# A change to a kernel

A Trainium2 kernel in raw Bass. Each change is traced through the code before it is run; then its result is given, and at the end why.

## The inputs

The reference program's inputs, by name, type and shape:

~~~text
L0_attn_a_x: float32 [4, 512, 128]
L0_attn_a_q_w: float32 [16, 64, 128]
L0_attn_a_q_b: float32 [16, 1, 64]
L0_attn_a_k_w: float32 [16, 64, 128]
L0_attn_a_k_b: float32 [16, 1, 64]
L0_attn_a_v_w: float32 [16, 64, 128]
L0_attn_a_v_b: float32 [16, 1, 64]
L0_attn_a_l_w: float32 [128, 1024]
L0_attn_a_l_b: float32 [1, 128]
L0_attn_b_w_attn: float32 [384, 128]
L0_attn_b_w_proj: float32 [128, 128]
L0_ffn_Wr: float32 [128, 16]
L0_ffn_Wg: float32 [16, 128, 64]
L0_ffn_Wu: float32 [16, 128, 64]
L0_ffn_Wd: float32 [16, 64, 128]
L0_ffn_Sg: float32 [128, 128]
L0_ffn_Su: float32 [128, 128]
L0_ffn_Sd: float32 [128, 128]
L1_attn_a_slope_rate: float32 [8, 1, 1]
L1_attn_a_qkvu_w: float32 [512, 128]
L1_attn_a_qkvu_b: float32 [512]
L1_attn_a_out_w: float32 [128, 128]
L1_attn_a_out_b: float32 [128]
L1_attn_a_theta: float32 [8, 1, 16]
L1_attn_b_w_norm_in: float32 [128]
L1_attn_b_w_norm_out: float32 [128]
L1_attn_b_router_w1: float32 [128, 64]
L1_attn_b_router_w2: float32 [64, 3]
L1_attn_b_router_b2: float32 [3]
L1_attn_b_ttt_w1: float32 [128, 32]
L1_attn_b_ttt_b1: float32 [32]
L1_attn_b_ttt_w2: float32 [32, 32]
L1_attn_b_ttt_b2: float32 [32]
L1_attn_b_lambdas: float32 [8]
L1_attn_b_slr_wq1: float32 [128, 32]
L1_attn_b_slr_wq2: float32 [128, 32]
L1_attn_b_slr_wk1: float32 [128, 32]
L1_attn_b_slr_wk2: float32 [128, 32]
L1_attn_b_slr_wv: float32 [128, 32]
L1_attn_b_slr_wo: float32 [32, 128]
L1_attn_b_slr_lam: float32 []
L1_attn_b_landmarks: float32 [64, 128]
L1_attn_b_mix_w: float32 [256, 128]
L1_attn_b_bus_compress: float32 [128, 128]
L1_attn_b_bus_expand: float32 [128, 128]
L1_attn_b_bus_publish: float32 [128, 128]
L1_ffn_W1: float32 [512, 128]
L1_ffn_b1: float32 [512]
L1_ffn_W2: float32 [128, 512]
L1_ffn_b2: float32 [128]
L2_attn_a_Wq: float32 [128, 128]
L2_attn_a_bq: float32 [128]
L2_attn_a_Wk: float32 [128, 128]
L2_attn_a_bk: float32 [128]
L2_attn_a_Wv: float32 [128, 128]
L2_attn_a_bv: float32 [128]
L2_attn_a_Wo: float32 [128, 128]
L2_attn_a_bo: float32 [128]
L2_attn_a_beta: float32 [1]
L2_attn_b_in_proj_w: float32 [512, 128]
L2_attn_b_conv_w: float32 [256, 4]
L2_attn_b_conv_b: float32 [256]
L2_attn_b_x_proj_w: float32 [96, 256]
L2_attn_b_dt_proj_w: float32 [256, 64]
L2_attn_b_dt_proj_b: float32 [256]
L2_attn_b_A_log: float32 [256, 16]
L2_attn_b_D: float32 [256]
L2_attn_b_out_proj_w: float32 [128, 256]
L2_ffn_gate_w: float32 [8, 128]
L2_ffn_gate_b: float32 [8]
L2_ffn_w1: float32 [8, 128, 176]
L2_ffn_b1: float32 [8, 176]
L2_ffn_w3: float32 [8, 128, 176]
L2_ffn_b3: float32 [8, 176]
L2_ffn_w2: float32 [8, 176, 128]
L2_ffn_b2: float32 [8, 128]
L2_ffn_sw1: float32 [128, 176]
L2_ffn_sb1: float32 [176]
L2_ffn_sw3: float32 [128, 176]
L2_ffn_sb3: float32 [176]
L2_ffn_sw2: float32 [176, 128]
L2_ffn_sb2: float32 [128]
L3_attn_a_qkv_w: float32 [128, 384]
L3_attn_a_qkv_b: float32 [384]
L3_attn_a_out_w: float32 [128, 128]
L3_attn_a_out_b: float32 [128]
L3_attn_b_in_proj_w: float32 [128, 512]
L3_attn_b_conv_w: float32 [256, 1, 4]
L3_attn_b_conv_b: float32 [256]
L3_attn_b_x_proj_w: float32 [256, 96]
L3_attn_b_dt_proj_w: float32 [64, 256]
L3_attn_b_dt_proj_b: float32 [256]
L3_attn_b_A_log: float32 [256, 16]
L3_attn_b_D_param: float32 [256]
L3_attn_b_out_proj_w: float32 [256, 128]
L3_ffn_wf: float32 [128, 128]
L3_ffn_uf: float32 [128, 128]
L3_ffn_bf: float32 [128]
L3_ffn_wi: float32 [128, 128]
L3_ffn_ui: float32 [128, 128]
L3_ffn_bi: float32 [128]
L3_ffn_wc: float32 [128, 128]
L3_ffn_uc: float32 [128, 128]
L3_ffn_bc: float32 [128]
L3_ffn_wo: float32 [128, 128]
L3_ffn_uo: float32 [128, 128]
L3_ffn_bo: float32 [128]
L3_ffn_in_c: float32 [128]
~~~

## The kernel

This version passes the check below. Parts that the changes do not touch are left out, as marked.

~~~python
from contextlib import ExitStack
import numpy as np
import concourse.bass as bass
from concourse import mybir
F32 = mybir.dt.float32
BF16 = mybir.dt.bfloat16
ALU = mybir.AluOpType
ACT = mybir.ActivationFunctionType
AX = mybir.AxisListType
B, S, D = 4, 512, 128
P = 128
TT = S // P
# ... lines 13 to 17 left out
        self.sem, self.per = sem, per
    def at(self, b, k):
        return b * self.per + k
# ... lines 21 to 52 left out
    def w(self, group, name, lo=0, hi=None):
        at, rows, width = self.columns[group][name]
        hi = width if hi is None else hi
        return self.weights[group][0:rows, at + lo:at + hi]
    def all_rows(self, group, name):
        at, _, width = self.columns[group][name]
# ... lines 59 to 63 left out
def normalise(nc, core, name):
    L = Layer(nc, name, core, [],
              centred=B,
              square=B,
              kept=B,
              var=B,
              eps=B,
              rstd=B,
# ... lines 72 to 74 left out
    with L.ctx:
        centred, square = L.sb("centred", [P, B, S]), L.sb("square", [P, B, S])
        small = L.sb("small", [P, 2, B, TT])
        diag = L.sb("diag", [P, B, TT, P])
# ... lines 79 to 90 left out
                        pe.wait_ge(L["square"].sem, L["square"].at(0, b + 1))
# ... lines 92 to 94 left out
                        mm.then_inc(L["var"].sem, 1)
                    b = step - 3
                    if b >= 0:
                        pe.wait_ge(L["diag"].sem, L["diag"].at(0, b + 1))
                        pe.wait_ge(L["kept"].sem, L["kept"].at(0, b + 1))
                        pe.matmul(banks[:, b, :], core.w("const", "ones"), diag[:, b, :, :], start=True, stop=True)\
                            .then_inc(L["spread"].sem, 1)
# ... lines 102 to 105 left out
                    act.activation(square[:, b, :], banks[:, b, :], ACT.Square).then_inc(L["square"].sem, 1)
# ... lines 107 to 111 left out
                        dve.wait_ge(L["square"].sem, L["square"].at(0, b + 1))
# ... lines 113 to 115 left out
                        dve.wait_ge(L["var"].sem, L["var"].at(0, b + 1))
                        dve.tensor_scalar(small[:, 0, b, :], ps_var[:, b, 0:TT], LN_EPS, None, ALU.add)\
                            .then_inc(L["eps"].sem, 1)
                    b = step - 2
                    if 0 <= b < B:
                        dve.wait_ge(L["rstd"].sem, L["rstd"].at(0, b + 1))
                        dve.tensor_tensor(diag[:, b, :, :], eye.unsqueeze(1).to_broadcast([P, TT, P]),
                                          small[:, 1, b, :].unsqueeze(2).to_broadcast([P, TT, P]), ALU.mult)\
                            .then_inc(L["diag"].sem, 1)
# ... lines 125 to 127 left out
                        dve.wait_ge(L["spread"].sem, L["spread"].at(0, b + 1))
# ... lines 129 to 133 left out
                    pool.wait_ge(L["eps"].sem, L["eps"].at(0, b + 1))
                    pool.tensor_tensor(small[:, 1, b, :], small[:, 0, b, :], core.w("const", "minus_half", 0, TT), ALU.pow)\
                        .then_inc(L["rstd"].sem, 1)
    L.close()
class NextNorm:
# ... lines 139 to 142 left out
        self.L, self.banks, self.steps, self.last = L, banks, steps, last
# ... lines 144 to 160 left out
    def centre(self, pe, b):
        L, n = self.L, b - self.first
        if not self.last:
            pe.wait_ge(L["done"].sem, L["done"].at(0, self.steps * (b + 1)))
        pe.wait_ge(self.xn.sem, self.xn.at(0, self.free(b)))
        pe.matmul(self.bank(b), L.core.w("const", "centre"), L.core.x[:, b * S:(b + 1) * S], start=True, stop=True,
                  skip_group_check=True).then_inc(self.centred.sem, 1)
    def square(self, act, b):
        n = b - self.first
        act.wait_ge(self.centred.sem, self.centred.at(0, n + 1))
        act.wait_ge(self.var_in.sem, self.var_in.at(0, n))
        act.activation(self.square_sb[:, :], self.bank(b), ACT.Square).then_inc(self.squared.sem, 1)
    def keep(self, dve, b):
        n = b - self.first
        dve.wait_ge(self.squared.sem, self.squared.at(0, n + 1))
        dve.wait_ge(self.xn.sem, self.xn.at(0, self.free(b)))
        dve.tensor_copy(self.kept[:, (b - self.first) % len(self.banks), :], self.bank(b)).then_inc(self.copied.sem, 1)
    def var(self, pe, b):
        n = b - self.first
        pe.wait_ge(self.squared.sem, self.squared.at(0, n + 1))
        pe.wait_ge(self.copied.sem, self.copied.at(0, n + 1))
        for t in range(TT):
            mm = pe.matmul(self.bank(b)[:, t:t + 1], self.square_sb[:, t * P:(t + 1) * P],
                           self.L.core.w("const", "mean", 0, 1), start=True, stop=True, skip_group_check=True)
        mm.then_inc(self.var_in.sem, 1)
    def eps(self, dve, b):
        n = b - self.first
        dve.wait_ge(self.var_in.sem, self.var_in.at(0, n + 1))
        dve.wait_ge(self.powered.sem, self.powered.at(0, n))
        dve.tensor_scalar(self.small[:, 0, :], self.bank(b)[:, 0:TT], LN_EPS, None, ALU.add).then_inc(self.eps_in.sem, 1)
    def rstd(self, pool, b):
        n = b - self.first
        pool.wait_ge(self.eps_in.sem, self.eps_in.at(0, n + 1))
        pool.wait_ge(self.diag_in.sem, self.diag_in.at(0, n))
        pool.tensor_tensor(self.small[:, 1, :], self.small[:, 0, :], self.L.core.w("const", "minus_half", 0, TT), ALU.pow)\
            .then_inc(self.powered.sem, 1)
    def diag(self, dve, b):
        n = b - self.first
        dve.wait_ge(self.powered.sem, self.powered.at(0, n + 1))
        dve.wait_ge(self.spread_in.sem, self.spread_in.at(0, n))
        dve.tensor_tensor(self.diag_sb[:, :, :], self.L.core.w("const", "eye").unsqueeze(1).to_broadcast([P, TT, P]),
                          self.small[:, 1, :].unsqueeze(2).to_broadcast([P, TT, P]), ALU.mult)\
            .then_inc(self.diag_in.sem, 1)
    def spread(self, pe, b):
        n = b - self.first
        pe.wait_ge(self.diag_in.sem, self.diag_in.at(0, n + 1))
        pe.wait_ge(self.eps_in.sem, self.eps_in.at(0, n + 1))
        pe.matmul(self.bank(b), self.L.core.w("const", "ones"), self.diag_sb[:, :, :], start=True, stop=True,
                  skip_group_check=True).then_inc(self.spread_in.sem, 1)
    def scale(self, dve, b):
        n = b - self.first
        dve.wait_ge(self.copied.sem, self.copied.at(0, n + 1))
        dve.wait_ge(self.spread_in.sem, self.spread_in.at(0, n + 1))
        dve.tensor_tensor(self.L.core.xn[:, b * S:(b + 1) * S], self.kept[:, (b - self.first) % len(self.banks), :], self.bank(b), ALU.mult)\
            .then_inc(self.xn.sem, 1)
HEADS, HD = 16, 64
def query_softmax_attention(nc, core, name, inner):
# ... lines 218 to 221 left out
    L = Layer(nc, name, core, ["mha"], **NextNorm.SIGNALS,
              v_ps=2 * TT * B, v_sb=2 * TT * B, qk_ps=2 * GROUPS, qk_sb=2 * GROUPS,
              scores=STEPS, top=STEPS, shift=STEPS, probs=2 * STEPS, inverse=STEPS, vs=STEPS,
              ctx_ps=STEPS, ctx_sb=GROUPS, joined=GROUPS, done=GROUPS)
    with L.ctx:
        w = lambda n, lo, hi: core.w("mha", n, lo, hi)
        scale = float(HD) ** -0.5
# ... lines 229 to 235 left out
        ps_ctx, misc, last = L.ps("ps_ctx", [P, S]), L.ps("misc", [P, 2, S]), L.ps("last", [P, S])
        nx = NextNorm(L, last[:, :], steps=PAIRS)
# ... lines 238 to 460 left out
    L = Layer(nc, name, core, [group], **NextNorm.SIGNALS, **NextNorm.LAST,
              logits=1, route=23, expd=1, turned=1, parts_in=1, weights=B, weights_in=B,
              up=N, first=N, product=N, silu=N, spread=B * routed, hidden=B * routed, down=N, added=B, cast=4, done=B)
# ... lines 464 to 481 left out
        nx = NextNorm(L, aux[:, :])
        late = NextNorm(L, out[:, 0, :], last=True)
# ... lines 484 to 498 left out
                pe.wait_ge(L["in_xn"].sem, L["in_xn"].at(0, 1))
# ... lines 500 to 508 left out
                pe.wait_ge(L["in_xn"].sem, L["in_xn"].at(0, 1))
# ... lines 510 to 525 left out
        def spread(pe, n):
            b, m = tile_of(n)
            pe.wait_ge(L["parts_in"].sem, L["parts_in"].at(0, 1))
            pe.wait_ge(L["hidden"].sem, L["hidden"].at(0, routed_before(n)))
            pe.matmul(psc[:, :], pick16[:, m * P:(m + 1) * P], part_rows[:, b * S:(b + 1) * S], start=True, stop=True)\
                .then_inc(L["spread"].sem, 1)
# ... lines 532 to 585 left out
            dve.wait_ge(L["spread"].sem, L["spread"].at(0, routed_before(n) + 1))
# ... lines 587 to 778 left out
KJ, KG = 4, 4
KEPT, RECENT = 391, 64
DROPPED = S - KEPT
# ... lines 782 to 790 left out
def keep_attention(nc, core, name, inner, last_in):
# ... lines 792 to 794 left out
    L = Layer(nc, name, core, ["keep", "bitffn"], **NextNorm.SIGNALS, **NextNorm.LAST, eye16=1, later16=1, blank=3, rowsum=2, total=1, gamma=2, scaled=2, rounded=2, clipped=2, ones_first=1, ones_rows=2 * B - 1, v_one=1,
              front=2 * B, high=2 * B, rest=2 * B, mid=2 * B, low=2 * B, loaded=16 * 24 * B,
              s1=B * SPB, top1=B * SPB, exp1=B * KJ * 16, fold1=B * KJ, sum1=B * KJ * 2, total1=B * KJ * 2, inv1=B * KJ * TT, hits=B * KJ * TT,
              choice=2 * ROUNDS + 13, masked0=64, masked1=64, masked2=64, masked3=64,
              s2=SLOTS, top2=SLOTS, lower=4 * B * KT, rows=B * KT, q2=B * KT,
              st=2 * SLOTS, exp2=2 * SLOTS, av=PAIRS, c_sb=B * KJ, c_turn=B * KJ, c_inv=B * KJ, c_out=B * KJ,
              pv=B, v=B, o_turn=B, o_sb=B, projected=B, done=B)
    with L.ctx:
        w = lambda n, *a: core.w("keep", n, *a)
        scale = float(KHD) ** -0.5
# ... lines 805 to 809 left out
        shared = L.sb("shared", [P, 3 * KG * S])
# ... lines 811 to 827 left out
        nx = NextNorm(L, ring[:, 0, :], buffers=(rest[:, 0:1, :], rest[:, 1, :], fold[:, :, :]))
        late = NextNorm(L, ring[:, 5, :], last=True, buffers=(outs_t[:, :].unsqueeze(1), c_sb[:, :], fold[:, :, :]))
        probs1, at = {}, 0
# ... lines 831 to 855 left out
                pe.wait_ge(L["in_xn"].sem, L["in_xn"].at(0, 1))
            pe.matmul(aux[:, :], w(("wq", "wk")[i]), core.xn[:, b * S:(b + 1) * S], start=True, stop=True)\
                .then_inc(L["front"].sem, 1)
        def high_part(act, b, i):
            n = 2 * b + i
            act.wait_ge(L["front"].sem, L["front"].at(0, n + 1))
# ... lines 862 to 923 left out
                pe.wait_ge(L["in_xn"].sem, L["in_xn"].at(0, 1))
# ... lines 925 to 1002 left out
        def choose(dve):
# ... lines 1004 to 1015 left out
            last = best[:, (DROPPED - 1) % 8:(DROPPED - 1) % 8 + 1]
# ... lines 1017 to 1169 left out
                pe.wait_ge(L["in_xn"].sem, L["in_xn"].at(0, 1))
# ... lines 1171 to 1376 left out
LH, LHD = 8, 16
FG = 2
HG = LH // FG
LROWS = 32
def linear_attention(nc, core, name, inner, last_in):
    L = Layer(nc, name, core, ["light"], **NextNorm.SIGNALS, **NextNorm.LAST, masks=LH, growth=1, blank=2, angle=16, table=FG,
# ... lines 1383 to 1385 left out
              var=B, eps=B, rstd=B, diag=B, spread=B, scaled=B, projected=B, done=B)
    with L.ctx:
# ... lines 1388 to 1398 left out
        state = L.sb("state", [P, 2, FG, TT, HG * LHD])
        energy = L.sb("energy", [P, LH, S])
        square, gated = L.sb("square", [P, S]), L.sb("gated", [P, S])
        sums, diag = L.sb("sums", [P, 2, TT]), L.sb("diag", [P, TT, P])
        front = L.ps("front", [P, 2, S])
        heads = L.ps("heads", [P, HG, S])
        mix, last = L.ps("mix", [P, S]), L.ps("last", [P, S])
        nx, late = NextNorm(L, last[:, :]), NextNorm(L, last[:, :], last=True)
# ... lines 1407 to 1418 left out
                pe.wait_ge(L["in_xn"].sem, L["in_xn"].at(0, 1))
# ... lines 1420 to 1424 left out
                    pe.wait_ge(L["state"].sem, L["state"].at(0, b))
# ... lines 1426 to 1468 left out
            pe.wait_ge(L["state"].sem, L["state"].at(0, b + 1))
# ... lines 1470 to 1484 left out
            pe.wait_ge(L["square"].sem, L["square"].at(0, b + 1))
# ... lines 1486 to 1489 left out
            mm.then_inc(L["var"].sem, 1)
        def spread_rstd(pe, b):
            pe.wait_ge(L["diag"].sem, L["diag"].at(0, b + 1))
            pe.wait_ge(L["eps"].sem, L["eps"].at(0, b + 1))
            pe.matmul(mix[:, :], core.w("const", "ones"), diag[:, :, :], start=True, stop=True, skip_group_check=True)\
                .then_inc(L["spread"].sem, 1)
# ... lines 1496 to 1499 left out
                pe.wait_ge(L["in_xn"].sem, L["in_xn"].at(0, 1))
# ... lines 1501 to 1522 left out
            act.wait_ge(L["var"].sem, L["var"].at(0, b))
            act.activation(square[:, :], mix[:, :], ACT.Square).then_inc(L["square"].sem, 1)
# ... lines 1525 to 1571 left out
                .then_inc(L["state"].sem, 1)
        def gate(dve, b):
            dve.wait_ge(L["square"].sem, L["square"].at(0, b + 1))
# ... lines 1575 to 1578 left out
            dve.wait_ge(L["var"].sem, L["var"].at(0, b + 1))
            dve.wait_ge(L["rstd"].sem, L["rstd"].at(0, b))
            dve.tensor_scalar(sums[:, 0, :], mix[:, 0:TT], 1e-6, None, ALU.add).then_inc(L["eps"].sem, 1)
        def make_diag(dve, b):
            dve.wait_ge(L["rstd"].sem, L["rstd"].at(0, b + 1))
            dve.wait_ge(L["spread"].sem, L["spread"].at(0, b))
            dve.tensor_tensor(diag[:, :, :], eye.unsqueeze(1).to_broadcast([P, TT, P]),
                              sums[:, 1, :].unsqueeze(2).to_broadcast([P, TT, P]), ALU.mult).then_inc(L["diag"].sem, 1)
        def scale_gated(dve, b):
            dve.wait_ge(L["spread"].sem, L["spread"].at(0, b + 1))
# ... lines 1589 to 1841 left out
def landmark_layer(nc, core, name, inner, last_in):
# ... lines 1843 to 1851 left out
    with L.ctx:
# ... lines 1853 to 1877 left out
        drive = (joined, mix)
# ... lines 1879 to 2407 left out
def pair_attention(nc, core, name, inner, last_in):
# ... lines 2409 to 2411 left out
    with L.ctx:
# ... lines 2413 to 2428 left out
        def project(pe, b):
            if b == 0:
                pe.wait_ge(L["prep"].sem, L["prep"].at(0, 4))
            if b == B - 1 and last_in:
                pe.wait_ge(L["in_xn"].sem, L["in_xn"].at(0, 1))
# ... lines 2434 to 2449 left out
        def project_out(pe, b):
            if b == 0 and last_in:
                pe.wait_ge(L["in_xn"].sem, L["in_xn"].at(0, 1))
# ... lines 2453 to 2509 left out
        with nc.Block() as block:
# ... lines 2511 to 2534 left out
            def _(act):
                act.activation(col[:, 0, 2:3], w("beta"), ACT.Exp).then_inc(L["expb"].sem, 1)
# ... lines 2537 to 2600 left out
def cell(nc, core, name, last_in):
    L = Layer(nc, name, core, ["cell"], **NextNorm.LAST, start=1, gates=3 * B, opened=3 * B, kept=B, new=B, state=B,
              first=B, answer=B, answered=B, done=B)
    with L.ctx:
# ... lines 2605 to 2612 left out
        def from_input(pe, b):
            if b >= 2:
                pe.wait_ge(L["opened"].sem, L["opened"].at(0, 3 * (b - 1)))
            if b == B - 1 and last_in:
                pe.wait_ge(L["in_xn"].sem, L["in_xn"].at(0, 1))
            for j, m in enumerate(("wf", "wi", "wc")):
                pe.matmul(ps[:, b % 2, j, :], w(m), xn(b), start=True, stop=False)
        def from_state(pe, b):
            pe.wait_ge(L["start"].sem, L["start"].at(0, 1))
            pe.wait_ge(L["state"].sem, L["state"].at(0, b))
            for j, m in enumerate(("uf", "ui", "uc")):
                pe.matmul(ps[:, b % 2, j, :], w(m), c[:, :], start=False, stop=True).then_inc(L["gates"].sem, 1)
        def answer_input(pe, b):
            if last_in:
                pe.wait_ge(L["in_xn"].sem, L["in_xn"].at(0, 1))
            pe.wait_ge(L["answered"].sem, L["answered"].at(0, max(b - 1, 0)))
            pe.matmul(out[:, b % 2, :], w("wo"), xn(b), start=True, stop=False).then_inc(L["first"].sem, 1)
        def answer_state(pe, b):
            pe.wait_ge(L["state"].sem, L["state"].at(0, B))
            pe.matmul(out[:, b % 2, :], w("uo"), c[:, :], start=False, stop=True).then_inc(L["answer"].sem, 1)
        with nc.Block() as block:
# ... lines 2634 to 2657 left out
            def _(act):
# ... lines 2659 to 2669 left out
                for b in range(B):
                    act.wait_ge(L["answer"].sem, L["answer"].at(0, b + 1))
                    act.wait_ge(L["done"].sem, L["done"].at(0, max(b - 1, 0)))
                    if b == 0:
                        act.wait_ge(L["state"].sem, L["state"].at(0, B))
# ... lines 2675 to 2677 left out
            def _(dve):
                dve.tensor_copy(c[:, :], w("in_c").to_broadcast([P, S])).then_inc(L["start"].sem, 1)
# ... lines 2680 to 2682 left out
                for b in range(B):
                    dve.wait_ge(L["opened"].sem, L["opened"].at(0, 3 * b + 1))
                    dve.wait_ge(L["start"].sem, L["start"].at(0, 1))
                    dve.wait_ge(L["state"].sem, L["state"].at(0, b))
# ... lines 2687 to 2691 left out
                    dve.tensor_tensor(c[:, :], ig[:, :], h[:, 0, :], ALU.add).then_inc(L["state"].sem, 1)
# ... lines 2693 to 2700 left out
            def _(pool):
                if last_in:
                    late.rstd(pool, B - 1)
    L.close()
DI, NS, CONV, RANK = 256, 16, 4, 64
CT = DI // P
def state_space(nc, core, name, g, inner, last_in):
    PAIRS = B * NS
    RING = 3
    L = Layer(nc, name, core, [g], **NextNorm.SIGNALS, **NextNorm.LAST, consts=1, a_exp=1, a_neg=1, taps=CT,
              skip_diag=CT,
              xps=CT, xraw=1, u=CT, zps=CT, zraw=CT, zs=CT,
# ... lines 2713 to 2719 stand in the diff
        w = lambda n, *at: core.w(g, n, *at)
        w_taps = L.sb("w_taps", [P, CONV, DI])
        skip_diag = L.sb("skip_diag", [P, CT, P])
        zs, delta = (L.sb(n, [P, 2, CT, S]) for n in ("zs", "delta"))
        u, du = (L.sb(n, [P, CT, S]) for n in ("u", "du"))
# ... lines 2725 to 2729 left out
        spread16 = L.sb("spread16", [3 * R, NS, P], BF16)
        scratch = nc.dram_tensor(f"{name}_rows", (B, NS * S), F32, kind="Internal").ap()
        a = L.sb("a", [P, CT, NS])
        bsb = L.sb("bsb", [P, RING, 2, S])
        drive = L.sb("drive", [P, RING, CT, S])
        state, read = (L.sb(n, [P, 2, CT, S]) for n in ("state", "read"))
        y = L.sb("y", [P, CT, S])
        positive = L.sb("positive", [P, CT, S])
        decay, py = L.ps("decay", [P, 2, CT, S]), L.ps("py", [P, CT, S])
# ... lines 2739 to 2745 stand in the diff
        def pre_bank(b, t):
            return decay[:, 0, 0, :] if b == 0 and t == 0 else front[:, :]
        def z_bank(b, t):
            return front[:, :] if b else decay[:, 1, t, :]
        def project_z(pe, b, t):
# ... lines 2751 to 2762 stand in the diff
                .then_inc(L["zps"].sem, 1)
        def project_x(pe, b, t, taps):
            if taps[0] == 0 and b == 1 and t == 0:
# ... lines 2766 to 2772 stand in the diff
                pe.wait_ge(L["in_xn"].sem, L["in_xn"].at(0, 1))
            ps = x_bank(b, t)
            for back in taps:
# ... lines 2776 to 2780 left out
        def project_low(pe, b):
            pe.wait_ge(L["u"].sem, L["u"].at(b, CT))
            for t in range(CT):
                mm = pe.matmul(front[:, :], w("w_x", t * P, (t + 1) * P), u[:, t, :],
                               start=t == 0, stop=t == CT - 1)
            mm.then_inc(L["low"].sem, 1)
        def project_delta(pe, b, t):
            pe.wait_ge(L["low_sb"].sem, L["low_sb"].at(b, 1))
            if b and t:
                pe.wait_ge(L["soft_abs"].sem, L["soft_abs"].at(b, t))
                pe.wait_ge(L["soft_pos"].sem, L["soft_pos"].at(b, t))
            pe.matmul(pre_bank(b, t), core.all_rows(g, "w_dt")[P - RANK:, t * P:(t + 1) * P], low[P - RANK:, :],
                      start=True, stop=True).then_inc(L["pre"].sem, 1)
        def project_out(pe, b):
            pe.wait_ge(L["gated"].sem, L["gated"].at(b, CT))
            if b + 2 < B:
                pe.wait_ge(L["soft_abs"].sem, L["soft_abs"].at(b + 2, CT))
                pe.wait_ge(L["soft_pos"].sem, L["soft_pos"].at(b + 2, CT))
# ... lines 2799 to 2805 left out
        def spread_c(pe, k):
            b, n = divmod(k, NS)
            if n == 0:
                pe.wait_ge(L["split"].sem, L["split"].at(b, 5))
            if k:
                pe.wait_ge(L["read"].sem, L["read"].at(0, k))
            pe.matmul(pc[:, :], spread16[:, n, :], parts[:, b % 2, :], start=True, stop=True)\
                .then_inc(L["rows_c"].sem, 1)
        def add_skip(pe, b, t):
# ... lines 2815 to 2820 stand in the diff
            pe.wait_ge(L["read"].sem, L["read"].at(0, k + 1))
            for t in range(CT):
                mm = pe.matmul(py[:, t, :], eye, read[:, k % 2, t, :], start=False, stop=k % NS == NS - 1,
                               skip_group_check=True)
            mm.then_inc(L["summed"].sem, 1)
        def between(pe, b, n):
            if b + 1 < B:
                if n < 4:
# ... lines 2829 to 2852 stand in the diff
                if n == 5:
                    nx.spread(pe, 0)
                if n == 7:
                    project_out(pe, b - 1)
                if n == 8:
                    pe.wait_ge(L["done"].sem, L["done"].at(b - 1, 1))
                    nx.centre(pe, 1)
                if n == 9:
                    nx.var(pe, 1)
                if n == 11:
                    nx.spread(pe, 1)
                if n == 12:
                    nx.centre(pe, 2)
                if n == 13:
                    nx.var(pe, 2)
                if n == 15:
                    nx.spread(pe, 2)
        def raw_z(act, b, t):
            act.wait_ge(L["zps"].sem, L["zps"].at(b, t + 1))
            if b >= 2:
                act.wait_ge(L["gated"].sem, L["gated"].at(b - 2, t + 1))
            act.activation(zs[:, b % 2, t, :], front[:, :], ACT.Copy).then_inc(L["zraw"].sem, 1)
        def raw_x(act, b):
            act.wait_ge(L["xps"].sem, L["xps"].at(b, 1))
            act.wait_ge(L["du"].sem, L["du"].at(b - 1, CT))
# ... lines 2878 to 2889 stand in the diff
                act.wait_ge(L["du"].sem, L["du"].at(b - 1, CT))
                act.wait_ge(L["summed"].sem, L["summed"].at(b - 1, 1))
            if b and t == 0:
                act.wait_ge(L["xraw"].sem, L["xraw"].at(b - 1, 1))
                act.activation(u[:, 0, :], u[:, 0, :], ACT.Silu).then_inc(L["u"].sem, 1)
            else:
                act.activation(u[:, t, :], x_bank(b, t), ACT.Silu, bias=w("conv_b", t, t + 1)).then_inc(L["u"].sem, 1)
        def magnitude(act, b, t):
            act.wait_ge(L["pre"].sem, L["pre"].at(b, t + 1))
            if b >= 2:
                act.wait_ge(L["decay"].sem, L["decay"].at(b - 1, 0))
            act.activation(delta[:, b % 2, t, :], pre_bank(b, t), ACT.Abs, bias=w("dt_b", t, t + 1))\
                .then_inc(L["soft_abs"].sem, 1)
        def positive_part(act, b, t):
            act.wait_ge(L["pre"].sem, L["pre"].at(b, t + 1))
            if b:
                act.wait_ge(L["delta"].sem, L["delta"].at(b - 1, t + 1))
            act.activation(positive[:, t, :], pre_bank(b, t), ACT.Relu, bias=w("dt_b", t, t + 1))\
                .then_inc(L["soft_pos"].sem, 1)
        def soft_exp(act, b, t):
            act.wait_ge(L["soft_abs"].sem, L["soft_abs"].at(b, t + 1))
# ... lines 2911 to 2923 left out
        def decays(act, k, t):
            b, n = divmod(k, NS)
            if n == 0:
                act.wait_ge(L["delta"].sem, L["delta"].at(b, t + 1))
            if k >= 2:
                act.wait_ge(L["state"].sem, L["state"].at(0, k - 1))
            act.activation(decay[:, k % 2, t, 1:], delta[:, b % 2, t, 1:], ACT.Exp, scale=a[:, t, n:n + 1])\
                .then_inc(L["decay"].sem, 1)
# ... lines 2932 to 2946 left out
        def add_positive(dve, b, t):
            dve.wait_ge(L["soft_log"].sem, L["soft_log"].at(b, t + 1))
            dve.wait_ge(L["soft_pos"].sem, L["soft_pos"].at(b, t + 1))
            dve.tensor_tensor(delta[:, b % 2, t, :], delta[:, b % 2, t, :], positive[:, t, :], ALU.add)\
# ... lines 2951 to 2957 stand in the diff
                                   decay[:, k % 2, :, :].rearrange("p t s -> p (t s)"),
                                   drive[:, k % RING, :, :].rearrange("p t s -> p (t s)"), 0.0,
                                   ALU.mult, ALU.add).then_inc(L["state"].sem, 1)
        def read_out(dve, k):
            dve.wait_ge(L["state"].sem, L["state"].at(0, k + 1))
            dve.wait_ge(L["rows_c"].sem, L["rows_c"].at(0, k + 1))
            if k >= 2:
                dve.wait_ge(L["summed"].sem, L["summed"].at(0, k - 1))
            dve.tensor_tensor(read[:, k % 2, :, :], state[:, k % 2, :, :],
                              pc[:, :].unsqueeze(1).to_broadcast([P, CT, S]), ALU.mult).then_inc(L["read"].sem, 1)
        def gate(dve, b):
            for t in range(CT):
                dve.wait_ge(L["summed"].sem, L["summed"].at(b, NS))
                dve.wait_ge(L["zs"].sem, L["zs"].at(b, t + 1))
                if b:
                    dve.wait_ge(L["projected"].sem, L["projected"].at(b - 1, 1))
                dve.tensor_tensor(y[:, t, :], py[:, t, :], zs[:, b % 2, t, :], ALU.mult).then_inc(L["gated"].sem, 1)
        def finish(dve, b):
            dve.wait_ge(L["projected"].sem, L["projected"].at(b, 1))
            dve.tensor_tensor(core.batch(b), front[:, :], core.batch(b), ALU.add).then_inc(L["done"].sem, 1)
# ... lines 2978 to 2989 stand in the diff
                spread_c(pe, 0)
                for t in range(CT):
# ... lines 2992 to 3004 stand in the diff
                    nx.var(pe, B - 1)
# ... lines 3006 to 3022 stand in the diff
                act.wait_ge(L["zeroed"].sem, L["zeroed"].at(0, 1))
                for k in range(PAIRS):
                    b, n = divmod(k, NS)
                    ahead = b + 1 < B
                    decays(act, k, 0)
                    decays(act, k, 1)
# ... lines 3029 to 3053 stand in the diff
                        nx.square(act, (n - 4) // 5)
                if inner == B:
                    nx.square(act, B - 1)
            @block.vector
            def _(dve):
                for t in range(CT):
                    dve.tensor_tensor(w_taps[:, :, t * P:(t + 1) * P],
                                      w("w_in", t * P, (t + 1) * P).unsqueeze(1).to_broadcast([P, CONV, P]),
                                      w("conv_rows").rearrange("p (i c) -> p i c", i=CONV)[:, :, t * P:(t + 1) * P], ALU.mult)\
                        .then_inc(L["taps"].sem, 1)
# ... lines 3064 to 3075 stand in the diff
                dve.tensor_scalar(a[:, :, :], a[:, :, :], -1.0, None, ALU.mult).then_inc(L["a_neg"].sem, 1)
                for t in range(CT):
# ... lines 3078 to 3084 stand in the diff
                    if k:
                        read_out(dve, k - 1)
# ... lines 3087 to 3107 stand in the diff
                        if n == 5:
                            nx.eps(dve, 0)
                        if n == 6:
# ... lines 3111 to 3115 left out
                        if n == 10:
                            nx.keep(dve, 1)
                        if n == 11:
                            nx.eps(dve, 1)
# ... lines 3120 to 3125 left out
                        if n == 15:
                            nx.eps(dve, 2)
# ... lines 3128 to 3132 left out
                if inner == B:
                    nx.keep(dve, B - 1)
                    nx.eps(dve, B - 1)
# ... lines 3136 to 3138 left out
            def _(sync):
                for b in range(B):
                    sync.wait_ge(L["low_sb"].sem, L["low_sb"].at(b, 1))
                    sync.dma_start(scratch[b].rearrange("(n s) -> n s", s=S), low[0:NS, :]).then_inc(L["rows_out"].sem, 16)
                    sync.wait_ge(L["rows_out"].sem, L["rows_out"].at(b, 16))
# ... lines 3144 to 3164 stand in the diff
                    pool.wait_ge(L[f"bsb{k // 2 % RING}"].sem, L[f"bsb{k // 2 % RING}"].at(k // 2 // RING, 16))
                    if k >= RING:
                        pool.wait_ge(L["state"].sem, L["state"].at(0, k - RING + 1))
# ... lines 3168 to 3175 stand in the diff
                if inner == B:
                    nx.rstd(pool, B - 1)
    L.close()
# ... lines 3179 to 3181 left out
VARIANTS = 4
def elu_attention(nc, core, name, inner, last_in):
    L = Layer(nc, name, core, ["elu"], **NextNorm.SIGNALS, **NextNorm.LAST, blank=3,
              pq=B, pk=B, relu=2 * B, expo=2 * B, feats=2 * B, variant=B, pv=B, v=B, kturn=B, ktok=B,
              states=B, state=(TT - 1) * B, energy=VARIANTS * B, masked=4 * VARIANTS * B, mixed=VARIANTS * B,
              c_sb=VARIANTS * B, c_turn=VARIANTS * B, norm=2 * VARIANTS * B, outs=VARIANTS * B,
              turned=B, outs_sb=B, projected=B, done=B)
    with L.ctx:
# ... lines 3190 to 3195 left out
        state = L.sb("state", [P, 2, TT - 1, VARIANTS, P])
# ... lines 3197 to 3202 left out
        pmix, last = L.ps("mix", [P, S]), L.ps("last", [P, S])
# ... lines 3204 to 3209 left out
        def project_q(pe, b):
            if b == B - 1 and last_in:
                pe.wait_ge(L["in_xn"].sem, L["in_xn"].at(0, 1))
            if b:
                pe.wait_ge(L["state"].sem, L["state"].at(0, (TT - 1) * b))
# ... lines 3215 to 3251 left out
        def mix(pe, b, j):
            n = VARIANTS * b + j
            if j == 0:
                pe.wait_ge(L["state"].sem, L["state"].at(0, (TT - 1) * (b + 1)))
# ... lines 3256 to 3288 left out
        def project_out(pe, b):
            pe.wait_ge(L["outs_sb"].sem, L["outs_sb"].at(0, b + 1))
            pe.wait_ge(L["nx_xn"].sem, L["nx_xn"].at(0, b))
            if b == 0 and last_in:
                pe.wait_ge(L["in_xn"].sem, L["in_xn"].at(0, 1))
            pe.matmul(last[:, :], w("wo"), outs_t[:, :], start=True, stop=True, skip_group_check=True)\
                .then_inc(L["projected"].sem, 1)
        def expand(act, b, i):
# ... lines 3297 to 3302 left out
            act.activation(expo[:, i, :], front[:, i, :], ACT.Exp, bias=w(bias)).then_inc(L["expo"].sem, 1)
# ... lines 3304 to 3334 left out
        def take_states(dve, b):
            by_head = lambda m: m.rearrange("p (r j e) -> p r j e", r=4, j=VARIANTS)
            for t in range(1, TT):
# ... lines 3338 to 3341 left out
                dve.tensor_tensor(state[:, b % 2, t - 1, :, :].rearrange("p j (r w) -> p r j w", r=4)[:, :, :, 0:EW],
                                  by_head(front[:, 0, at:at + EH * EW]), by_head(core.w("const", "block16")),
                                  ALU.mult).then_inc(L["state"].sem, 1)
# ... lines 3345 to 3746 left out
~~~

## The check

Each version is built for the chip and then run in the instruction-level simulator with its race detector on. The run must end, and the outputs must be finite and agree with the reference within bounds. A version can fail by a data race, a semaphore race, a deadlock, NaN or inf, wrong values, a read of memory that it has not written, or a refusal by the build. The simulator fills memory that was never written with NaN and refuses most reads of bytes that still belong to an earlier tile.

## Change 1, to the kernel above

~~~diff
--- before.py
+++ after.py
@@ -2713,7 +2713,7 @@
               low=1, low_sb=1, split=5,
               pre=CT, soft_abs=CT, soft_exp=CT, soft_log=CT, soft_pos=CT, delta=CT, du=CT,
               rows_out=16, bsb0=16, bsb1=16, bsb2=16, rows_c=NS, zeroed=1,
-              decay=2 * NS, drive=NS, state=NS, read=NS, summed=NS,
+              decay=2 * NS, drive=NS, drive_first=1, state=NS, read=NS, summed=NS,
               gated=CT, projected=1, done=1)
     with L.ctx:
         R = 2 * NS
@@ -2739,7 +2739,7 @@
         pc, front = (L.ps(n, [P, S]) for n in ("pc", "front"))
         kept, square = L.sb("kept", [P, 1, S]), L.sb("square", [P, S])
         nx = NextNorm(L, front[:, :], buffers=(kept, square, square[:, :].rearrange("p (t q) -> p t q", q=P)))
-        late = NextNorm(L, front[:, :], last=True, shared=nx)
+        late = NextNorm(L, py[:, 0, :], last=True, shared=nx)
         eye = core.w("const", "eye")
         def x_bank(b, t):
             return decay[:, 0, 0, :] if b == 0 and t == 1 else front[:, :]
@@ -2751,12 +2751,10 @@
             if b and t == 0:
                 pe.wait_ge(L["soft_abs"].sem, L["soft_abs"].at(b, CT))
                 pe.wait_ge(L["soft_pos"].sem, L["soft_pos"].at(b, CT))
-            if b == 1 and t == 0 and last_in:
-                pe.wait_ge(L["in_xn"].sem, L["in_xn"].at(0, 1))
             if b >= 2 and t == 0:
                 pe.wait_ge(L["done"].sem, L["done"].at(b - 2, 1))
             if b and t:
-                pe.wait_ge(L["zraw"].sem, L["zraw"].at(b - 1, t))
+                pe.wait_ge(L["zraw"].sem, L["zraw"].at(b, t))
             if b == B - 1 and last_in:
                 pe.wait_ge(L["in_xn"].sem, L["in_xn"].at(0, 1))
             pe.matmul(z_bank(b, t), w("w_in", DI + t * P, DI + (t + 1) * P), core.normed(b), start=True, stop=True)\
@@ -2766,7 +2764,7 @@
                 pe.wait_ge(L["soft_abs"].sem, L["soft_abs"].at(0, CT))
                 pe.wait_ge(L["soft_pos"].sem, L["soft_pos"].at(0, CT))
             if taps[0] == 0 and b >= 2 and t == 0:
-                pe.wait_ge(L["zraw"].sem, L["zraw"].at(b - 2, CT))
+                pe.wait_ge(L["zraw"].sem, L["zraw"].at(b - 1, CT))
             if taps[0] == 0 and b and t:
                 pe.wait_ge(L["xraw"].sem, L["xraw"].at(b - 1, 1))
             if b == B - 1 and last_in:
@@ -2815,6 +2813,8 @@
             if b:
                 pe.wait_ge(L["gated"].sem, L["gated"].at(b - 1, t + 1))
             else:
+                if last_in:
+                    pe.wait_ge(L["in_xn"].sem, L["in_xn"].at(0, 1))
                 pe.wait_ge(L["skip_diag"].sem, L["skip_diag"].at(0, t + 1))
             pe.matmul(py[:, t, :], skip_diag[:, t, :], u[:, t, :], start=True, stop=False, skip_group_check=True)
         def add_up(pe, k):
@@ -2829,24 +2829,15 @@
                     project_x(pe, b + 1, n // 2, (0, 1) if n % 2 == 0 else (2, 3))
                 if n == 6:
                     project_low(pe, b + 1)
-                if n in (7, 9):
-                    project_delta(pe, b + 1, (n - 7) // 2)
+                if n in (7, 8):
+                    project_delta(pe, b + 1, n - 7)
                 if n == 11 and b:
                     project_out(pe, b - 1)
-                if b == 0 and last_in:
-                    if n == 10:
-                        pe.wait_ge(L["soft_abs"].sem, L["soft_abs"].at(1, CT))
-                        pe.wait_ge(L["soft_pos"].sem, L["soft_pos"].at(1, CT))
-                        late.centre(pe, B - 1)
-                    if n == 11:
-                        late.var(pe, B - 1)
-                    if n == 13:
-                        late.spread(pe, B - 1)
                 if n in (14, 15):
                     project_z(pe, b + 1, n - 14)
             else:
                 if n == 2:
-                    pe.wait_ge(L["zraw"].sem, L["zraw"].at(b - 1, CT))
+                    pe.wait_ge(L["zraw"].sem, L["zraw"].at(b, CT))
                     nx.centre(pe, 0)
                 if n == 3:
                     nx.var(pe, 0)
@@ -2878,12 +2869,8 @@
             act.wait_ge(L["summed"].sem, L["summed"].at(b - 1, 1))
             act.activation(u[:, 0, :], front[:, :], ACT.Identity, bias=w("conv_b", 0, 1)).then_inc(L["xraw"].sem, 1)
         def silu_z(act, b, t):
-            if b:
-                act.wait_ge(L["zraw"].sem, L["zraw"].at(b - 1, t + 1))
-                act.activation(zs[:, b % 2, t, :], zs[:, b % 2, t, :], ACT.Silu).then_inc(L["zs"].sem, 1)
-            else:
-                act.wait_ge(L["zps"].sem, L["zps"].at(0, t + 1))
-                act.activation(zs[:, 0, t, :], z_bank(0, t), ACT.Silu).then_inc(L["zs"].sem, 1)
+            act.wait_ge(L["zraw"].sem, L["zraw"].at(b, t + 1))
+            act.activation(zs[:, b % 2, t, :], zs[:, b % 2, t, :], ACT.Silu).then_inc(L["zs"].sem, 1)
         def silu_x(act, b, t):
             act.wait_ge(L["xps"].sem, L["xps"].at(b, t + 1))
             if b:
@@ -2951,7 +2938,10 @@
                 .then_inc(L["delta"].sem, 1)
         def scan(dve, k):
             dve.wait_ge(L["decay"].sem, L["decay"].at(0, CT * (k + 1)))
-            dve.wait_ge(L["drive"].sem, L["drive"].at(0, k + 1))
+            if k:
+                dve.wait_ge(L["drive"].sem, L["drive"].at(0, k))
+            else:
+                dve.wait_ge(L["drive_first"].sem, L["drive_first"].at(0, 1))
             if k >= 2:
                 dve.wait_ge(L["read"].sem, L["read"].at(0, k - 1))
             dve.tensor_tensor_scan(state[:, k % 2, :, :].rearrange("p t s -> p (t s)"),
@@ -2978,12 +2968,18 @@
         with nc.Block() as block:
             @block.tensor
             def _(pe):
+                if last_in:
+                    late.centre(pe, B - 1)
                 for t in range(CT):
                     pe.wait_ge(L["taps"].sem, L["taps"].at(0, t + 1))
                     project_x(pe, 0, t, (0, 1, 2, 3))
+                    if last_in and t == 0:
+                        late.var(pe, B - 1)
+                project_low(pe, 0)
                 for t in range(CT):
                     project_z(pe, 0, t)
-                project_low(pe, 0)
+                if last_in:
+                    late.spread(pe, B - 1)
                 for t in range(CT):
                     project_delta(pe, 0, t)
                 pe.wait_ge(L["consts"].sem, L["consts"].at(0, 1))
@@ -2992,13 +2988,13 @@
                     add_skip(pe, 0, t)
                 for k in range(PAIRS):
                     b, n = divmod(k, NS)
+                    between(pe, b, n)
                     if k + 1 < PAIRS:
                         spread_c(pe, k + 1)
                     if b and n == 0:
                         for t in range(CT):
                             add_skip(pe, b, t)
                     add_up(pe, k)
-                    between(pe, b, n)
                 project_out(pe, B - 1)
                 if inner == B:
                     nx.centre(pe, B - 1)
@@ -3006,17 +3002,17 @@
                     nx.spread(pe, B - 1)
             @block.scalar
             def _(act):
+                if last_in:
+                    late.square(act, B - 1)
                 for t in range(CT):
                     silu_x(act, 0, t)
-                for t in range(CT):
-                    silu_z(act, 0, t)
                 copy_low(act, 0)
+                act.activation(a[:, :, :], w("a_log").rearrange("p (t n) -> p t n", t=CT), ACT.Exp)\
+                    .then_inc(L["a_exp"].sem, 1)
                 for t in range(CT):
                     magnitude(act, 0, t)
                 for t in range(CT):
                     soft_exp(act, 0, t)
-                act.activation(a[:, :, :], w("a_log").rearrange("p (t n) -> p t n", t=CT), ACT.Exp)\
-                    .then_inc(L["a_exp"].sem, 1)
                 for t in range(CT):
                     soft_log(act, 0, t)
                 act.wait_ge(L["a_neg"].sem, L["a_neg"].at(0, 1))
@@ -3029,25 +3025,23 @@
                     if n in (1, 2) and b:
                         raw_z(act, b, n - 1)
                     if ahead:
-                        if n == 3:
+                        if n == 4:
                             raw_x(act, b + 1)
                         if n == 6:
                             for t in range(CT):
                                 silu_x(act, b + 1, t)
-                        if n == 8:
+                        if n == 9:
                             copy_low(act, b + 1)
-                        if n in (9, 11):
-                            magnitude(act, b + 1, (n - 9) // 2)
-                            positive_part(act, b + 1, (n - 9) // 2)
-                        if n == 11:
+                        if n in (10, 11):
+                            magnitude(act, b + 1, n - 10)
+                            positive_part(act, b + 1, n - 10)
+                        if n == 12:
                             for t in range(CT):
                                 soft_exp(act, b + 1, t)
-                        if n == 12:
+                        if n == 13:
                             for t in range(CT):
                                 soft_log(act, b + 1, t)
-                        if n == 13 and b == 0 and last_in:
-                            late.square(act, B - 1)
-                    if n == 6 and b:
+                    if n == 6:
                         for t in range(CT):
                             silu_z(act, b, t)
                     if not ahead and n in (4, 10, 14):
@@ -3064,12 +3058,21 @@
                 for t in range(CT):
                     dve.tensor_scalar(skip_diag[:, t, :], eye, w("skip", t, t + 1), None, ALU.mult)\
                         .then_inc(L["skip_diag"].sem, 1)
+                if last_in:
+                    late.keep(dve, B - 1)
+                    late.eps(dve, B - 1)
+                    late.diag(dve, B - 1)
                 split_parts(dve, 0)
+                if last_in:
+                    late.scale(dve, B - 1)
                 for t in range(CT):
                     dve.wait_ge(L["soft_abs"].sem, L["soft_abs"].at(0, t + 1))
                     dve.tensor_scalar(positive[:, t, :], pre_bank(0, t), w("dt_b", t, t + 1), 0.0, ALU.add, ALU.max)\
                         .then_inc(L["soft_pos"].sem, 1)
-                dve.wait_ge(L["zs"].sem, L["zs"].at(0, CT))
+                for t in range(CT):
+                    dve.wait_ge(L["zps"].sem, L["zps"].at(0, t + 1))
+                    dve.tensor_copy(zs[:, 0, t, :], z_bank(0, t)).then_inc(L["zraw"].sem, 1)
+                dve.wait_ge(L["zraw"].sem, L["zraw"].at(0, CT))
                 dve.wait_ge(L["soft_pos"].sem, L["soft_pos"].at(0, CT))
                 dve.memset(decay[:, :, :, 0:1], 0.0).then_inc(L["zeroed"].sem, 1)
                 dve.wait_ge(L["a_exp"].sem, L["a_exp"].at(0, 1))
@@ -3078,7 +3081,12 @@
                     add_positive(dve, 0, t)
                 dve.wait_ge(L["delta"].sem, L["delta"].at(0, CT))
                 dve.wait_ge(L["u"].sem, L["u"].at(0, CT))
-                dve.tensor_tensor(du[:, 1, :], delta[:, 0, 1, :], u[:, 1, :], ALU.mult).then_inc(L["du"].sem, 1)
+                for t in range(CT):
+                    dve.tensor_tensor(du[:, t, :], delta[:, 0, t, :], u[:, t, :], ALU.mult).then_inc(L["du"].sem, 1)
+                dve.wait_ge(L["du"].sem, L["du"].at(0, CT))
+                dve.wait_ge(L["bsb0"].sem, L["bsb0"].at(0, 16))
+                dve.tensor_tensor(drive[:, 0, :, :], du[:, :, :], bsb[:, 0, 0, :].unsqueeze(1).to_broadcast([P, CT, S]),
+                                  ALU.mult).then_inc(L["drive_first"].sem, 1)
                 for k in range(PAIRS):
                     b, n = divmod(k, NS)
                     scan(dve, k)
@@ -3087,21 +3095,13 @@
                     if b and n == 1:
                         gate(dve, b - 1)
                     if b + 1 < B:
-                        if n == 8:
+                        if n == 9:
                             split_parts(dve, b + 1)
-                        if n in (12, 13):
-                            add_positive(dve, b + 1, n - 12)
-                        if b and n == 13:
+                        if n == 13:
+                            for t in range(CT):
+                                add_positive(dve, b + 1, t)
+                        if b and n == 14:
                             finish(dve, b - 1)
-                        if b == 0 and last_in:
-                            if n == 12:
-                                late.keep(dve, B - 1)
-                            if n == 13:
-                                late.eps(dve, B - 1)
-                            if n == 14:
-                                late.diag(dve, B - 1)
-                            if n == 15:
-                                late.scale(dve, B - 1)
                     else:
                         if n == 4:
                             nx.keep(dve, 0)
@@ -3144,21 +3144,27 @@
                     for h in range(NS // 2):
                         j = b * NS // 2 + h
                         if j >= RING:
-                            sync.wait_ge(L["drive"].sem, L["drive"].at(0, 2 * (j - RING + 1)))
+                            sync.wait_ge(L["drive"].sem, L["drive"].at(0, 2 * (j - RING + 1) - 1))
+                            sync.wait_ge(L["drive_first"].sem, L["drive_first"].at(0, 1))
                         sync.dma_start(bsb[:, j % RING, :, :].rearrange("p i s -> p (i s)"),
                                        scratch[b, 2 * h * S:2 * (h + 1) * S].unsqueeze(0).to_broadcast([P, 2 * S]))\
                             .then_inc(L[f"bsb{j % RING}"].sem, 16)
             @block.gpsimd
             def _(pool):
+                if last_in:
+                    late.rstd(pool, B - 1)
                 pool.tensor_copy(spread16[:, :, :], core.w("const", "spread")[:, NS:].unsqueeze(2)
                                  .to_broadcast([3 * R, NS, P])).then_inc(L["consts"].sem, 1)
                 for k in range(PAIRS):
                     b, n = divmod(k, NS)
+                    if k == 0:
+                        pool.wait_ge(L["du"].sem, L["du"].at(0, CT))
+                        continue
                     if n == 0:
-                        for t in range(CT if b else 1):
+                        for t in range(CT):
                             pool.wait_ge(L["delta"].sem, L["delta"].at(b, t + 1))
                             pool.wait_ge(L["u"].sem, L["u"].at(b, t + 1))
-                            pool.wait_ge(L["drive"].sem, L["drive"].at(b, 0))
+                            pool.wait_ge(L["drive"].sem, L["drive"].at(b, -1))
                             pool.tensor_tensor(du[:, t, :], delta[:, b % 2, t, :], u[:, t, :], ALU.mult)\
                                 .then_inc(L["du"].sem, 1)
                         pool.wait_ge(L["du"].sem, L["du"].at(b, CT))
@@ -3168,8 +3174,6 @@
                     pool.tensor_tensor(drive[:, k % RING, :, :], du[:, :, :],
                                        bsb[:, k // 2 % RING, k % 2, :].unsqueeze(1).to_broadcast([P, CT, S]), ALU.mult)\
                         .then_inc(L["drive"].sem, 1)
-                    if k == 15 and last_in:
-                        late.rstd(pool, B - 1)
                     if b == B - 1 and n in (6, 12):
                         nx.rstd(pool, n // 6 - 1)
                 nx.rstd(pool, 2)
~~~

### Trace

1. The hunks in order.
- Signals: new `drive_first=1`.
- `late` moves from `front` to `py[:, 0, :]`.
- `project_z` drops the `in_xn` wait for b=1, and its `zraw` wait goes from `at(b - 1, t)` to `at(b, t)`.
- `project_x`: `zraw.at(b - 1, CT)`. `add_skip(0)` gains an `in_xn` wait.
- `between`: delta at n 7 and 8, late calls removed, `zraw.at(b, CT)` at n=2.
- `silu_z` is always in place in `zs`.
- `scan`: `drive.at(0, k)` or `drive_first`.
- PE prologue: late steps, `project_low` before z, and `between` ahead of `spread_c` and `add_up`.
- ACT: late square first, `silu_z(0)` moved to n=6, several n values shifted, `a_exp` earlier.
- DVE: late steps, z copies into `zs`, both `du` halves, the first drive.
- Sync: drive counts less one, plus `drive_first`. Pool: late `rstd` first, k=0 skipped, `drive.at(b, -1)`.

2. Can the late chain at the start lock up? PE `late.centre` writes `py` bank 0, and ACT's first instruction squares it. DVE finishes `w_taps` and `skip_diag`, which wait for nobody, then runs `late.keep`. PE `project_x(0,0)` needs only `taps`. `late.var` needs `squared` and `copied`. DVE `eps` needs `var_in`, pool `rstd` (now its first instruction) needs `eps_in`, and DVE `diag` needs `powered`. DVE `split_parts(0)` follows, fed by ACT `copy_low` and PE `project_low`, which stands before z and `late.spread`. `late.scale` then gets `spread_in`. No cycle.

3. Who else touches `py` bank 0? The first other writer is `add_skip(0,0)`. `late.scale` raises the xn signal after its read, and `add_skip` waits on `L["in_xn"]`. That closes the bank. The mapping of `late.xn` onto that name is in a left-out line, but later in_xn users depend on it in the same way. `square_sb` and `diag_sb` share bytes: `diag` follows `powered`, hence `eps` and `var`, so the square was already read.

4. PSUM at the start. x(0,1) uses decay bank [0,0], z(0,t) uses decay [1,t], low uses `front`, and pre uses [0,0] and `front`. `project_low` waits `u` = 2, so both x banks were read. `project_delta` waits `low_sb`, so `front` was read. DVE copies z to `zs[:, 0]` after `zps`, and the memset of `decay` column 0 waits `zraw` 2 and `soft_pos` 2. ACT decays wait `zeroed`. These are legal copies from PSUM by VectorE to fp32 SBUF.

5. Does `zraw` have two unordered incrementers? DVE gives 1 and 2, then `zeroed`, for which ACT waits before any `raw_z`. So 3 onwards always comes after 2. The new indices: `project_z(1,1)` waits `at(1,1)` = 3, which is `raw_z(1,0)`. `project_x(2,0)` waits `at(1,2)` = 4, and in the last batch n=2 waits `at(3,2)` = 8. All agree with the extra 2.

6. First drive. DVE writes `du` (count 2), waits for it and for `bsb0` = 16, and writes `drive[:,0]`. Sync needs only `low_sb` and its own DMA, so no cycle. Pool at k=0 waits `du` 2, and k=1 brings `drive` to 1, so after k it is k. `scan(k)` waits k. Slot 0 is rewritten at k=3 after `state` 1. Sync j=3 waits drive 1 (k=1 done) and `drive_first`, which covers both readers of slot 0. j=4 waits 3. The last, j=31, waits 57. For b=1, `du` waits `drive` 15; `drive_first` precedes scan 0, which pool has waited for.

7. Now that `between` precedes `spread_c(k+1)` and `add_up(k)`, how far can the others run while PE stands in `between(k)`? `rows_c` is k+1 and `summed` is k. `read_out(k)` may run, so DVE completes iteration k+1, and `scan(k+2)` needs read k+1, which is there. `decays(m)` needs `state` m-1, so ACT reaches k+4.

8. Test those bounds. k=2: `project_x(1,1)` needs `xraw` 1 from ACT at k=4. That needs `state` 3 and `summed` 1, within bounds. k=6: `u` from ACT k=6. n=7: `low_sb` from ACT n=9. n=8: `soft_abs`, `soft_pos` from ACT n=10. k=15: `zraw` 3 from ACT k=17, needing `state` 16, which is scan 15. k=16: `zraw` 4 from ACT k=18. k=30: `done` from DVE n=14, the same trip. All are inside.

9. Last batch. `nx.var(0)` at n=3 needs `keep(0)` at DVE n=4, allowed as k+1. `var(1)` at n=9 needs `keep(1)` at n=10, also k+1. The `diag(0)`, `scale(0)` and `finish(2)` lines fall in 3111 to 3115, between n=6 and n=10, so their exact trips are unseen.

10. The tail is tighter. At k=63 PE stands in `nx.spread(pe, 2)` before `add_up(63)`. The matching `diag` is in left-out lines 3128 to 3132. `read_out(63)` needs `rows_c` 64 and `summed` 62, both present. If `diag` stood after `gate(3)`, which needs `summed` 64, PE and DVE would block each other. The printed lines do not show that order, so it cannot be counted as found.

11. `front` in steady state. x t=0, then `raw_x` at n=4, x t=1, `silu_x` n=6, low, `copy_low` n=9, delta 0, `magnitude` and `positive_part` n=10, delta 1 and n=11, `project_out` n=11 waiting both soft signals, `finish` n=14, z waiting `done`. Each reuse has its wait.

12. `add_positive` for both t moves to n=13, where ACT runs `soft_log` in the same trip. ACT needs only `state` 12 there. `silu_z(0)` at k=6 comes long before `gate(0)` at k=17 and is waited for by `zs`. Removing the late code from `between` removes only its own waits.

13. The forecast is a pass. The riskiest new access is `late` in `py[:, 0, :]`, closed by the `in_xn` wait in `add_skip`. The remaining doubt is a deadlock at the unseen end of the DVE stream after the move of `between`.

Verdict before the run: it passes the check (chance of passing: 74 in 100).

### Result

The version passed the check. It also gave the right result on a Trainium2 chip.

## Why change 1 passed

A near version deadlocked:

~~~text
DeadlockException: Deadlock detected!
simulate(): machine quiescent with 28 timeline(s) still parked — deadlock:
  core 0 I-16335: parked on SemWait { wait: SyncWait { sync_type: semaphore, id: 141, ant_name: Some("l10_in_xn"), wait_mode: sem_ge_imm, wait_value: Some(1), wait_reg: None }, receive_overhead_ns: 29 }
  core 0 I-16855: parked on SemWait { wait: SyncWait { sync_type: semaphore, id: 176, ant_name: Some("l10_zps"), wait_mode: sem_ge_imm, wait_value: Some(3), wait_reg: None }, receive_overhead_ns: 8 }
[cut]
~~~

From that version to this one (the hunks that bear on the fault; 5 others are left out):

~~~diff
--- before.py
+++ after.py
@@ -2740,5 +2740,5 @@
         kept, square = L.sb("kept", [P, 1, S]), L.sb("square", [P, S])
         nx = NextNorm(L, front[:, :], buffers=(kept, square, square[:, :].rearrange("p (t q) -> p t q", q=P)))
-        late = NextNorm(L, front[:, :], last=True, shared=nx)
+        late = NextNorm(L, py[:, 0, :], last=True, shared=nx)
         eye = core.w("const", "eye")
         def x_bank(b, t):
@@ -2752,6 +2752,4 @@
                 pe.wait_ge(L["soft_abs"].sem, L["soft_abs"].at(b, CT))
                 pe.wait_ge(L["soft_pos"].sem, L["soft_pos"].at(b, CT))
-            if b == 1 and t == 0 and last_in:
-                pe.wait_ge(L["in_xn"].sem, L["in_xn"].at(0, 1))
             if b >= 2 and t == 0:
                 pe.wait_ge(L["done"].sem, L["done"].at(b - 2, 1))
@@ -2816,4 +2814,6 @@
                 pe.wait_ge(L["gated"].sem, L["gated"].at(b - 1, t + 1))
             else:
+                if last_in:
+                    pe.wait_ge(L["in_xn"].sem, L["in_xn"].at(0, 1))
                 pe.wait_ge(L["skip_diag"].sem, L["skip_diag"].at(0, t + 1))
             pe.matmul(py[:, t, :], skip_diag[:, t, :], u[:, t, :], start=True, stop=False, skip_group_check=True)
@@ -2834,13 +2834,4 @@
                 if n == 11 and b:
                     project_out(pe, b - 1)
-                if b == 0 and last_in:
-                    if n == 11:
-                        pe.wait_ge(L["soft_abs"].sem, L["soft_abs"].at(1, CT))
-                        pe.wait_ge(L["soft_pos"].sem, L["soft_pos"].at(1, CT))
-                        late.centre(pe, B - 1)
-                    if n == 14:
-                        late.var(pe, B - 1)
-                    if n == 15:
-                        late.spread(pe, B - 1)
                 if n in (14, 15):
                     project_z(pe, b + 1, n - 14)
@@ -2978,10 +2969,16 @@
             @block.tensor
             def _(pe):
+                if last_in:
+                    late.centre(pe, B - 1)
                 for t in range(CT):
                     pe.wait_ge(L["taps"].sem, L["taps"].at(0, t + 1))
                     project_x(pe, 0, t, (0, 1, 2, 3))
+                    if last_in and t == 0:
+                        late.var(pe, B - 1)
                 project_low(pe, 0)
                 for t in range(CT):
                     project_z(pe, 0, t)
+                if last_in:
+                    late.spread(pe, B - 1)
                 for t in range(CT):
                     project_delta(pe, 0, t)
@@ -3062,5 +3059,11 @@
                     dve.tensor_scalar(skip_diag[:, t, :], eye, w("skip", t, t + 1), None, ALU.mult)\
                         .then_inc(L["skip_diag"].sem, 1)
+                if last_in:
+                    late.keep(dve, B - 1)
+                    late.eps(dve, B - 1)
+                    late.diag(dve, B - 1)
                 split_parts(dve, 0)
+                if last_in:
+                    late.scale(dve, B - 1)
                 for t in range(CT):
                     dve.wait_ge(L["soft_abs"].sem, L["soft_abs"].at(0, t + 1))
@@ -3090,6 +3093,4 @@
                     if k:
                         read_out(dve, k - 1)
-                    if b == 1 and n == 0 and last_in:
-                        late.scale(dve, B - 1)
                     if b and n == 1:
                         gate(dve, b - 1)
~~~

The easiest place to break is PE's own order around the late norm. Here `late.centre`, `late.var` and `late.spread` all stand in the PE prologue, and the first PE wait on `in_xn` that follows is in `add_skip(pe, 0, t)`. `late.scale` needs only the copy and that spread, so it can raise `in_xn`. The same wait keeps `add_skip` from overwriting `py[:, 0, :]` while scale reads it. With late out of `front`, `project_z` for b = 1 no longer needs its wait.

The near version kept that wait. `project_z(1, 0)` ran at k = 14, while `late.spread` stood at n == 15. PE waited for a signal that its own later matmul had to enable. The message fits: one instruction parks on `l10_in_xn` >= 1, and ACT's `raw_z(1, 0)` at k = 17 parks on `l10_zps` >= 3. DVE likely stops in `read_out(15)`, before `late.scale`: it needs `rows_c` 16, and PE has given 15. The kernel before the change had spread at n == 13, ahead of `project_z` at n = 14. The rule comes from the code: a queue must not wait for a result of its own later instruction.

The trace in hindsight. The forecast was right. Steps 2 and 3 decided it: the prologue chain has no cycle, and `add_skip` guards `py` bank 0. Steps 7 and 8 recount correctly: `between(k)` starts with `rows_c` k+1 and `summed` k, and ACT can reach k+4. Step 3 rests on an unprinted mapping of `late.xn` to `in_xn`; the near message fits it. Step 9 guesses where `diag(0)`, `scale(0)` and `finish(2)` stand, and step 10 leaves the tail open; the pass settles that neither deadlocks. Step 12 passes over one removed line, the b = 1 wait on `in_xn` in `project_z`. It had guarded `front` against late's read and is not needed once late uses `py`.

To carry over. When a multi-engine chain is moved within unrolled loops, list one queue's instructions by trip number and check that each wait comes after every instruction of that queue which the awaited signal needs. When the chain changes PSUM bank, check that the guard moves to the new bank's next writer.
